# A change to a kernel

A Trainium2 kernel in raw Bass. Each change is traced through the code before it is run; then its result is given, and at the end why.

## The inputs

From the reference program:

~~~python
kernel_name = 'mk_prb_d2_jaxref_r8_6b1a92'
~~~

The reference program's inputs, by name, type and shape:

~~~text
L0_attn_hidden_states: float32 [2, 1024, 256]
L0_attn_W_qkvz: float32 [256, 12288]
L0_attn_W_ba: float32 [256, 64]
L0_attn_conv_w: float32 [8192, 4]
L0_attn_dt_bias: float32 [32]
L0_attn_A_log: float32 [32]
L0_attn_norm_w: float32 [128]
L0_attn_W_out: float32 [4096, 256]
L0_ffn_W_r: float32 [8, 256]
L0_ffn_b_r: float32 [8]
L0_ffn_W1: float32 [1024, 256]
L0_ffn_b1: float32 [1024]
L0_ffn_W2: float32 [256, 1024]
L0_ffn_b2: float32 [256]
L0_ffn_A1: float32 [8, 8, 256]
L0_ffn_B1: float32 [8, 1024, 8]
L0_ffn_A2: float32 [8, 8, 1024]
L0_ffn_B2: float32 [8, 256, 8]
L1_attn_Wq: float32 [16, 256]
L1_attn_Wk: float32 [16, 256]
L1_attn_Wog: float32 [256, 256]
L1_attn_Wig: float32 [256, 256]
L1_attn_Wo: float32 [256, 256]
L1_attn_g_norm_w: float32 [256]
L1_ffn_w_gate: float32 [256, 1024]
L1_ffn_w_up: float32 [256, 1024]
L1_ffn_w_down: float32 [1024, 256]
~~~

## The kernel

This version passes the check below. Parts that the changes do not touch are left out, as marked.

~~~python
from contextlib import ExitStack, contextmanager
import concourse.bass as bass
from concourse import mybir
F32 = mybir.dt.float32
U32 = mybir.dt.uint32
ALU = mybir.AluOpType
ACT = mybir.ActivationFunctionType
AX = mybir.AxisListType
P = 128
B, T, D = 2, 1024, 256
KT = D // P
C = T // P
NT = B * C
HK, HV, DK = 16, 32, 128
U = 4
STEPS = HK * C
# ... lines 17 to 23 stand in the diff
    def __init__(self, i, off):
        self.i, self.off = i, off
        self.live = i is not None or 0 <= off < STEPS
        self.c = off % C
    def count(self, own, per):
        return own if self.i is None else per * self.i + own
    def at(self, scale=1, add=0):
        return self.count(scale * self.off + add, scale * SLOTS)
    def done(self, back=0):
        return self.at(1, 1 - back)
    def pairs(self, scale=1, add=0):
        return self.count(scale * (self.off // 2) + add, scale * SLOTS // 2)
    def head(self, scale=1, add=0):
        return self.count(scale * (self.off // C) + add, scale * SLOTS // C)
# ... lines 38 to 40 left out
    def back(self, lag):
        return Step(self.i, self.k - lag)
# ... lines 43 to 45 left out
def phase_semaphores(nc):
    held = []
    def new(name):
        held.append(nc.alloc_semaphore(name))
# ... lines 50 to 53 left out
def masks(nc, ctx):
    sb = lambda n, s, d=F32: ctx.enter_context(nc.sbuf_tensor(n, s, d))
    m = {
        "ident": sb("ident", [P, P]),
        "le": sb("le", [P, P]),
        "gt": sb("gt", [P, P]),
        "ones": sb("ones", [P, P]),
    }
    made = ctx.enter_context(nc.semaphore("masks_made"))
    m["made"] = made
    with nc.Block() as block:
        @block.gpsimd
        def _(pool):
            for k in ("ident", "le", "gt", "ones"):
                last = pool.memset(m[k][:], 0.0 if k == "ident" else 1.0)
            last.then_inc(made, 1)
            pool.wait_ge(made, 1)
            pool.affine_select(out=m["ident"][:], in_=m["ident"][:], compare_op=ALU.not_equal, fill=1.0,
                               base=0, pattern=[[-1, P]], channel_multiplier=1)
            pool.affine_select(out=m["le"][:], in_=m["le"][:], compare_op=ALU.is_ge, fill=0.0,
                               base=0, pattern=[[1, P]], channel_multiplier=-1)
            pool.affine_select(out=m["gt"][:], in_=m["gt"][:], compare_op=ALU.is_ge, fill=0.0,
# ... lines 76 to 82 stand in the diff
        sb = lambda n, sh, d=F32: ctx.enter_context(nc.sbuf_tensor(n, sh, d))
        ev = ctx.enter_context(phase_semaphores(nc))
        wkq, wv, ckq, cv, wkq_in, wv_in = (hd[k] for k in ("wkq", "wv", "ckq", "cv", "wkq_in", "wv_in"))
# ... lines 86 to 88 left out
        raw = [sb(f"raw{h}", [P, 2, B, 259]) for h in range(2)]
        conv = [sb(f"conv{h}", [P, 2, B, 256]) for h in range(2)]
        ykq = [sb(f"ykq{r}", [P, 2, B, 256]) for r in range(4)]
        yv = sb("yv", [P, 2, B, 256])
        gs = [sb(f"gs{r}", [P, NKIND, U]) for r in range(8)]
        ty = [sb(f"ty{r}", [P, 10, 4]) for r in range(8)]
# ... lines 95 to 101 stand in the diff
        kd = [sb(f"kd{r}", [P, U, P]) for r in range(RING)]
        vb = [sb(f"vb{r}", [P, U, P]) for r in range(RING)]
        Tp = [sb(f"Tp{r}", [P, 2, U, 64]) for r in range(2)]
        Wp = [sb(f"Wp{r}", [P, 2, U, 64]) for r in range(2)]
        Wf = sb("Wf", [P, U, P])
# ... lines 107 to 125 left out
        bank = [ctx.enter_context(nc.psum_tensor(f"bank{i}", [P, 512], F32)) for i in range(8)]
        bU = [b[:].rearrange("p (u n) -> p u n", u=U) for b in bank]
        bB = [b[:].rearrange("p (b n) -> p b n", b=B) for b in bank]
        bH = [b[:, 0:256].rearrange("p (u n) -> p u n", u=U) for b in bank]
        bG = [b[:, 256:512].rearrange("p (u n) -> p u n", u=U) for b in bank]
# ... lines 131 to 133 left out
        def units(d, first, n):
            return bass.AP(tensor=d.tensor, offset=first * UNIT, ap=[[P, P], [UNIT, n], [1, P]])
        def diagonal(d, a):
            return bass.AP(tensor=d.tensor, offset=a * 64 * (P + 1), ap=[[P, 64], [UNIT, 2 * U], [1, 64]])
        def blocks(d):
            return bass.AP(tensor=d.tensor, offset=0, ap=[[16 * (P + 1), 64], [P, 16], [1, 16]])
# ... lines 140 to 147 stand in the diff
        (xs_rdy, w1_rdy, w2_rdy, w3_rdy, t64_rdy, xs64_rdy, w64_rdy) = (ev(n) for n in (
            "xs_rdy", "w1_rdy", "w2_rdy", "w3_rdy", "t64_rdy", "xs64_rdy", "w64_rdy"))
        (tanh_rdy, zt_rdy, oq_rdy, ssq_rdy, exp_rdy, kd_rdy, vb_rdy, ssg_rdy, araw_rdy, braw_rdy, gT_rdy, gatn_rdy) = (
            ev(n) for n in ("tanh_rdy", "zt_rdy", "oq_rdy", "ssq_rdy", "exp_rdy", "kd_rdy", "vb_rdy", "ssg_rdy",
                            "araw_rdy", "braw_rdy", "gT_rdy", "gatn_rdy"))
        (acc_rdy, R_rdy, zz_rdy, y_rdy, Us_rdy, N_rdy, S_rdy, o_rdy, gat_rdy, attn_rdy) = (ev(n) for n in (
# ... lines 154 to 162 stand in the diff
        qk_mm, qk_out = ev("ln1_qk_mm"), ev("ln1_qk_out")
        lst = sb("ln1_stats", [P, NT, 6])
# ... lines 165 to 175 left out
        def ends(eng, s, sem, t, back=0):
            if s.i is None:
                wait(eng, sem, min(t.done(back), STEPS))
        def held(eng, val):
            if not isinstance(val, int):
                eng.to_reg(val)
            return val
        def wait(eng, sem, val):
            if not (isinstance(val, int) and val <= 0):
                eng.wait_ge(sem, val)
# ... lines 186 to 191 left out
        with nc.Block() as block:
            @block.sync
            def _(sp):
                wq = ins["L0_attn_W_qkvz"].rearrange("(k p) (h c) -> p k h c", p=P, h=HK)
                wo = ins["L0_attn_W_out"].rearrange("(h p) n -> p h n", p=P)
                cw = ins["L0_attn_conv_w"].rearrange("(n p) k -> p n k", p=P)
# ... lines 198 to 202 left out
                def weights(s):
# ... lines 204 to 207 left out
                    if t.c == 0 and not first:
                        free = held(sp, t.at(1, -1))
# ... lines 210 to 216 left out
                    if t.c == 1 and not first:
                        free = held(sp, t.at(1, -1))
                        sp.wait_ge(m["made"], 2)
                        wait(sp, y_rdy, free)
                        h = bass.ds(t.head(), 1)
                        sp.dma_start(wv[:], wq[:, :, h, 2 * P:4 * P]).then_inc(wv_in, 16)
                        sp.dma_start(cv[:], cw[:, bass.ds(t.head(2, 2 * HK), 2), :]).then_inc(wv_in, 16)
                    if t.c == 5:
                        free = held(sp, t.at(1, -5))
                        sp.wait_ge(m["made"], 2)
                        wait(sp, z_mm, free)
                        sp.dma_start(wz[:], wq[:, :, bass.ds(t.head(), 1), 4 * P:6 * P]).then_inc(wz_in, 16)
                    if t.c == 7:
                        free = held(sp, t.at(1, -7))
# ... lines 231 to 236 stand in the diff
                        return
                    rows, made, before, sent, solved = (held(sp, v) for v in (
                        t.pairs(ROWS, ROWS), t.pairs(1, 1), t.pairs(32), t.pairs(16, 16), t.at(1, -2)))
                    r = t.c // 2 % 2
                    sp.wait_ge(m["made"], 2)
                    wait(sp, row_rdy, rows)
# ... lines 243 to 245 left out
                    sp.wait_ge(m["made"], 2)
                    wait(sp, base_rdy, made)
# ... lines 248 to 260 left out
                def dump(s):
# ... lines 262 to 264 left out
                    made, read, sent, free = (held(sp, v) for v in (t.done(), t.pairs(16), t.at(16, 16), t.pairs()))
                    sp.wait_ge(m["made"], 2)
                    wait(sp, N_rdy, made)
                    wait(sp, blk_in, read)
                    sp.dma_start(units(nd, U * (t.c % 2), U), N[t.c % RING][:]).then_inc(n_out, 16)
                    if t.c % 2:
                        sp.wait_ge(m["made"], 2)
                        wait(sp, n_out, sent)
# ... lines 273 to 278 stand in the diff
                pipeline(sp, body)
                sp.wait_ge(t_in, 32 * PAIRS)
                sp.wait_ge(w_in, 32 * PAIRS)
            @block.gpsimd
            def _(pool):
# ... lines 284 to 287 left out
                pool.wait_ge(m["made"], 2)
# ... lines 289 to 298 left out
                def step_gates(s):
                    t = s.back(S_F - 1)
                    if not t.live:
                        return
                    pool.wait_ge(m["made"], 2)
# ... lines 304 to 313 stand in the diff
                        return
                    y = ty[t.c]
                    made, free = held(pool, t.done()), held(pool, t.done(6))
                    pool.wait_ge(m["made"], 2)
                    pool.wait_ge(ssq_rdy, made)
                    wait(pool, gatn_rdy, free)
                    pool.tensor_scalar(y[:, SSE, :], y[:, SSQ, :], 4e-6, None, ALU.add).then_inc(sse_rdy, 1)
                    pool.wait_ge(sse_rdy, t.done())
                    pool.tensor_tensor(y[:, NRM, :], y[:, SSE, :], mhalf[:], ALU.pow).then_inc(nrm_rdy, 1)
                    pool.wait_ge(nrm_rdy, t.done())
# ... lines 324 to 329 left out
                def causal(s):
                    t = s.back(S_F)
                    if not t.live:
                        return
                    pool.wait_ge(exp_rdy, t.done())
                    pool.tensor_tensor(ET[:], ET[:], le4[:], ALU.mult).then_inc(ET_rdy, 1)
# ... lines 336 to 385 left out
                def base_first(s):
                    t = s.back(S_F)
                    if not t.live or t.c % 2 == 0:
                        return
                    base_start(t)
                    for j in range(1, 6):
                        base_row(t, j)
                def base_rest(s):
# ... lines 394 to 398 left out
                    pool.wait_ge(m["made"], 2)
                    pool.wait_ge(row_rdy, t.pairs(ROWS, ROWS))
                    pool.tensor_copy(Wb[:], Tb[:].rearrange("p i c -> p c i")).then_inc(base_rdy, 1)
                def norm_scale(s):
                    c = last_chunk(s, S_E + 1)
                    if c is None or c >= C:
# ... lines 405 to 407 left out
                    pool.tensor_scalar(lrs[:, two], lmv[:, two, 1], LN_EPS, None, ALU.add).then_inc(ln_ve, 1)
# ... lines 409 to 421 stand in the diff
            def _(pe):
                pe.wait_ge(setup, 4)
                def state_in(s):
                    t = s.back(S_D)
# ... lines 426 to 485 left out
                def x64(s):
# ... lines 487 to 489 left out
                    T = Tp[t.c // 2 % 2][:, t.c % 2]
# ... lines 491 to 497 left out
                def w64(s):
# ... lines 499 to 506 left out
                    i.then_inc(w64_mm, 1)
                def front_tp(s):
# ... lines 509 to 512 left out
                    wait(pe, y_rdy, t.pairs(2, 1))
                    wait(pe, kd_rdy, t.done(1))
                    for j in range(2):
# ... lines 516 to 530 stand in the diff
                        return
                    y = kq_of(t)
                    wait(pe, N_rdy, t.done(1))
                    wait(pe, attn_rdy, t.done(1))
                    for b in range(B):
                        i = pe.matmul(bB[3][:, b], chunk(y, t, 0, b), y[:, :, b, (t.c % 2) * P:(t.c % 2 + 1) * P],
                                      start=True, stop=True)
                    i.then_inc(gram_mm, 1)
                def values(s):
# ... lines 540 to 548 left out
                    i.then_inc(v_tp, 1)
                def project(s, j):
# ... lines 551 to 554 left out
                    if t.c % 2:
                        pe.wait_ge(wv_in, t.head(32, 32))
                    else:
                        pe.wait_ge(wkq_in, t.head(64, 64))
                    if j:
# ... lines 560 to 566 stand in the diff
                        i = pe.matmul(bank[1 - j][:], w[:, k, j * P:(j + 1) * P],
                                      xnT[:, k, q * 512:(q + 1) * 512].rearrange("p (c b n) -> p b c n", c=2, b=B),
                                      start=(k == 0), stop=(k == KT - 1))
                    i.then_inc(pb_mm if j else pa_mm, 1)
                def zproj(s):
                    t = s.back(S_L)
                    if not t.live:
# ... lines 574 to 580 stand in the diff
                            n = 2 * t.c + b
                            i = pe.matmul(bB[1][:, b], xnT[:, k, n * P:(n + 1) * P], wz[:, k, :],
                                          start=(k == 0), stop=(k == KT - 1))
                    i.then_inc(z_mm, 1)
                def solve(s):
# ... lines 586 to 589 left out
                    pe.wait_ge(w64_rdy, t.done())
# ... lines 591 to 639 left out
                def low_rank(s):
# ... lines 641 to 645 left out
                    pe.wait_ge(N_rdy, STEPS)
# ... lines 647 to 654 left out
                def body(s):
                    front_tp(s)
# ... lines 657 to 663 stand in the diff
                    project(s, 0)
                    solve(s)
# ... lines 666 to 677 left out
            def _(act):
# ... lines 679 to 699 left out
                def from_state(s):
# ... lines 701 to 703 left out
                    act.wait_ge(qs_mm, t.done())
# ... lines 705 to 708 left out
                def norms(s):
                    t = s.back(S_F)
                    if not t.live:
                        return
                    act.wait_ge(kq_tp, t.done())
# ... lines 714 to 727 stand in the diff
                        return
                    act.wait_ge(gs_rdy, t.done())
                    wait(act, up_mm, t.done(RING))
# ... lines 731 to 733 left out
                def vscale(s):
# ... lines 735 to 737 left out
                    act.wait_ge(v_tp, t.done())
                    act.wait_ge(der_rdy, t.done())
                    wait(act, R_rdy, t.done(RING))
                    for u in range(U):
                        i = act.activation(vb[t.c % RING][:, u, :], bU[0][:, u], ACT.Copy,
                                           scale=ty[t.c][:, VS, u // 2:u // 2 + 1])
# ... lines 744 to 752 left out
                def evac(s, j):
# ... lines 754 to 757 left out
                    act.wait_ge(pb_mm if j else pa_mm, t.done())
                    act.wait_ge(halo_rdy, t.done())
                    wait(act, y_rdy, t.done(2))
                    act.activation(raw[h][:, j, :, 3:], bB[1 - j], ACT.Copy)
                    act.activation(conv[h][:, j], bB[1 - j], ACT.Copy,
                                   scale=(cv if h else ckq)[:, j, 3:4]).then_inc(braw_rdy if j else araw_rdy, 1)
                def xev64(s):
                    t = s.back(S_L + 1)
                    if not t.live:
# ... lines 767 to 772 stand in the diff
                        return
                    act.wait_ge(g_tp, t.done())
                    for b in range(B):
                        i = act.activation(gT[:].rearrange("p (h v) (b n) -> p b v h n", h=2, b=B)[:, b],
# ... lines 777 to 787 left out
                def norm_ev(s):
# ... lines 789 to 792 left out
                    act.activation(xnT[:, :, 256 * c:256 * c + 256], bank[2][:].rearrange("p (k n) -> p k n", k=KT),
                                   ACT.Copy).then_inc(ln_out, 1)
                def low_rank_ev(s):
# ... lines 796 to 799 left out
                    act.activation(l2["qk"][:, 2 * c:2 * c + 2, :].rearrange("p n d -> p (n d)"), bank[3][:, 0:64],
                                   ACT.Copy).then_inc(qk_out, 1)
                def body(s):
                    ztanh(s)
                    norms(s)
# ... lines 805 to 818 stand in the diff
            @block.vector
            def _(dve):
                dve.wait_ge(setup, 4)
                for h in (slice(0, 64), slice(64, P)):
# ... lines 823 to 834 stand in the diff
                        return
                    dve.wait_ge(out_mm, t.done())
                    a = acc[:, 2 * t.c:2 * t.c + 2, :].rearrange("p b d -> p (b d)")
                    dve.tensor_tensor(a, a, bank[0][:], ALU.add).then_inc(acc_rdy, 1)
                def norm_stats(s):
# ... lines 840 to 842 left out
                    dve.wait_ge(acc_rdy, STEPS - C + c + 1)
# ... lines 844 to 897 left out
                def add_w3(s):
# ... lines 899 to 901 left out
                    W, T = Wp[t.c // 2 % 2], Tp[t.c // 2 % 2][0:64, t.c % 2]
# ... lines 903 to 958 left out
                def output(s):
# ... lines 960 to 962 left out
                    dve.wait_ge(au_mm, t.done())
                    dve.wait_ge(oq_rdy, t.done())
                    wait(dve, gatn_rdy, t.done(1))
                    dve.tensor_tensor(gat[:], oq[:], bU[6], ALU.add).then_inc(o_rdy, 1)
                    dve.wait_ge(o_rdy, t.done())
# ... lines 968 to 994 stand in the diff
                    add_w2(s)
# ... lines 996 to 1004 stand in the diff
E8, RK, FFN = 8, 8, 1024
ER, FT = E8 * RK, FFN // P
GA = ER + E8
def routed_tiles(nc, ctx):
    sb = lambda n, sh, d=F32: ctx.enter_context(nc.sbuf_tensor(n, sh, d))
# ... lines 1010 to 1017 left out
def front(nc, ins, m, l2, r, hd, x, xn, xnT):
# ... lines 1019 to 1022 left out
    with ExitStack() as ctx:
        tmp = lambda n, sh, d=F32: ctx.enter_context(nc.sbuf_tensor(n, sh, d))
        sem = ctx.enter_context(phase_semaphores(nc))
# ... lines 1026 to 1067 left out
        with nc.Block() as block:
            @block.sync
            def _(sp):
# ... lines 1071 to 1092 left out
                cw = ins["L0_attn_conv_w"].rearrange("(n p) k -> p n k", p=P)
# ... lines 1094 to 1101 left out
            def _(pool):
# ... lines 1103 to 1124 left out
                pool.tensor_tensor(gtb[:], sb_[:], m["gt"][:], ALU.mult)
# ... lines 1126 to 1273 left out
            def _(v):
                over = lambda t: t.unsqueeze(2).broadcast_to([P, NT, E8])
                rows = lambda t: t[:].unsqueeze(1).broadcast_to([P, NT, E8])
# ... lines 1277 to 1333 left out
                v.tensor_tensor(rd[:], m["ident"][:].unsqueeze(1).broadcast_to([P, NT, P]),
                                rs[:].unsqueeze(2).broadcast_to([P, NT, P]), ALU.mult).then_inc(r_rd, 1)
                v.wait_ge(r_dve, 10)
                v.tensor_tensor(oh[:, 0], oh[:, 0], oh[:, 1], ALU.subtract).then_inc(r_self, 1)
                v.wait_ge(r_self, 2)
# ... lines 1339 to 1345 stand in the diff
        sb = lambda n, sh, d=F32: ctx.enter_context(nc.sbuf_tensor(n, sh, d))
        sem = ctx.enter_context(phase_semaphores(nc))
        xa = sb("xa", [P, NT, HK, 2])
        ab = sb("ab", [P, NT * HV])
        l1 = sb("l1", [P, NT * HV])
# ... lines 1351 to 1357 stand in the diff
        def of(arr, b):
            return arr.rearrange("p (c b kh v) -> p b kh c v", b=B, kh=HK, v=2)[:, b]
        NS = NT // 4
        h0 = [sb("f_h0", [P, FT, 512])[:], xn[:].rearrange("p n d -> p (n d)").rearrange("p (f t) -> p f t", t=512)]
# ... lines 1362 to 1365 left out
        psH = ctx.enter_context(nc.psum_tensor("psH", [P, 3, 512], F32))
        psB = ctx.enter_context(nc.psum_tensor("psB", [P, 2, 512], F32))
# ... lines 1368 to 1372 left out
        ba = psB[:].rearrange("p a (n h) -> p (a n) h", h=4 * HK)
        with nc.Block() as block:
            @block.tensor
            def _(pe):
                def gate_in():
# ... lines 1378 to 1382 left out
                    i.then_inc(ba_rdy, 1)
                def gate_sums():
                    pe.wait_ge(dve_rdy, 2)
# ... lines 1386 to 1391 stand in the diff
                    if g >= 3:
# ... lines 1393 to 1403 left out
                def down(n):
                    s, at = n // 4, n % 4 * P
# ... lines 1406 to 1428 left out
                for g in range(FT * NS + FT + 2):
# ... lines 1430 to 1437 left out
                        down(n)
                    if g == FT * NS + 1:
# ... lines 1440 to 1445 stand in the diff
                    s, f = g // FT, g % FT
                    if s >= 2 and f == 0:
                        act.wait_ge(u0_mm, 4 * (s - 1))
                        act.wait_ge(hb_rdy, FT * (s - 1))
                    act.wait_ge(up0_mm, g + 1)
                    act.activation(h0[s % 2][:, f, :], psH[:, g % 3, :], ACT.Gelu_apprx_tanh,
                                   bias=b1c[:, f:f + 1]).then_inc(h0_rdy, 1)
                    if s >= 2 and f == 0:
                        act.wait_ge(ub_mm, 4 * (s - 1))
                    act.activation(hb[s % 2][:, f, :], psH[:, g % 3, :], ACT.Copy).then_inc(base_rdy, 1)
                def second(g):
                    part = hb[g // FT % 2][:, g % FT, :]
                    act.wait_ge(s1_rdy, g + 1)
                    act.activation(part, part, ACT.Gelu_apprx_tanh, bias=b1c[:, g % FT:g % FT + 1]).then_inc(h1_rdy, 1)
                for g in range(FT * NS + 1):
                    if g < FT * NS:
                        first(g)
                    if g:
                        second(g - 1)
                act.wait_ge(ba_rdy, 1)
                act.activation(gth[:], ba.rearrange("p n (h q) -> p n h q", q=4)[:, :, :, 0:2], ACT.Tanh, scale=0.5)
                act.activation(na[:], alog[:], ACT.Exp).then_inc(act_rdy, 1)
                act.wait_ge(dve_rdy, 1)
                act.activation(ab[:], xa[:].rearrange("p n h q -> p (n h q)"), ACT.Abs).then_inc(act_rdy, 1)
                act.wait_ge(act_rdy, 2)
                act.activation(l1[:], ab[:], ACT.Exp, scale=-1.0).then_inc(act_rdy, 1)
# ... lines 1472 to 1481 stand in the diff
                    if n >= 2:
# ... lines 1483 to 1485 left out
                def sums(g):
# ... lines 1487 to 1490 left out
                    v.tensor_tensor(part, part, psB[:, g % 2, :], ALU.add).then_inc(s1_rdy, 1)
# ... lines 1492 to 1527 left out
                def gate_log():
                    v.wait_ge(act_rdy, 4)
                    v.scalar_tensor_tensor(out=l1[:], in0=xa[:].rearrange("p n h q -> p (n h q)"), scalar=0.0, in1=l1[:],
                                           op0=ALU.max, op1=ALU.add).then_inc(gate_self, 1)
                    v.wait_ge(gate_self, 1)
                    v.scalar_tensor_tensor(out=ga[:].rearrange("p (n h) -> p n h", n=NT),
                                           in0=l1[:].rearrange("p (n h) -> p n h", n=NT), scalar=-1.0,
                                           in1=na[:].rearrange("p (a h) -> p a h", a=1).broadcast_to([P, NT, HV]),
                                           op0=ALU.mult, op1=ALU.mult).then_inc(dve_rdy, 1)
                def gate_out():
                    gf = gth[:].rearrange("p n h q -> p (n h q)")
                    v.tensor_scalar(gf, gf, 1.0, 0.5, ALU.add, ALU.mult).then_inc(gate_self, 1)
# ... lines 1540 to 1549 stand in the diff
                for g in range(FT * NS + FT + 2):
                    n = (g - FT) // 2
# ... lines 1552 to 1572 left out
def second_layer(nc, ins, m, l2, x, xn, xnT, out):
    DQ, H2 = 16, 64
    F, FT = 1024, 8
    with ExitStack() as ctx:
        sb = lambda n, sh, d=F32: ctx.enter_context(nc.sbuf_tensor(n, sh, d))
        sem = ctx.enter_context(phase_semaphores(nc))
# ... lines 1579 to 1585 left out
        with ExitStack() as c2:
# ... lines 1587 to 1597 left out
            with nc.Block() as block:
                @block.sync
                def _(sp):
                    sp.dma_start(wg[:], ins["L1_ffn_w_gate"].rearrange("(k p) f -> p k f", p=P)).then_inc(wide_in, 16)
                    sp.dma_start(wu[:], ins["L1_ffn_w_up"].rearrange("(k p) f -> p k f", p=P)).then_inc(wide_in, 16)
                    sp.dma_start(wd[:], ins["L1_ffn_w_down"].rearrange("(t p) d -> p t d", p=P)).then_inc(wide_in, 16)
                @block.gpsimd
                def _(g):
                    g.memset(pk[:], 0.0).then_inc(pk_zero, 1)
                @block.tensor
                def _(pe):
                    pe.wait_ge(act_s, 3)
                    for j, w in enumerate((midb, leb, gtb)):
                        i = pe.matmul(psc[:, j, 0:256], w[:], gf[:].rearrange("p n d -> p (n d)"), start=True, stop=True)
                    i.then_inc(pe_s, 1)
                    pe.wait_ge(dve_s, 8)
                    for n in range(NT):
                        i = pe.matmul(psg[0:2 * DQ, n:n + 1], gfB[:, n, :], m["ones"][:, 0:1], start=True, stop=True)
                    i.then_inc(pe_s, 1)
                @block.scalar
                def _(a):
                    a.wait_ge(dve_s, 2)
                    a.activation(q[:], q[:], ACT.Exp)
                    a.activation(k[:], k[:], ACT.Tanh, scale=0.5).then_inc(act_s, 1)
                    a.wait_ge(dve_s, 6)
                    a.activation(gf[:], k[:], ACT.Exp).then_inc(act_s, 1)
                    a.wait_ge(act_s, 2)
                    a.activation(gf[:], gf[:], ACT.Ln, bias=1.0).then_inc(act_s, 1)
                    a.wait_ge(pe_s, 1)
                    v = lambda j: psc[:, j, 0:256].rearrange("p (n d) -> p n d", d=DQ)
                    a.activation(ex[:, 0], v(0), ACT.Exp, scale=-1.0)
                    a.activation(ex[:, 1], v(0), ACT.Exp)
                    a.activation(ex[:, 2], v(1), ACT.Exp, scale=-1.0)
                    a.activation(ex[:, 3], v(2), ACT.Exp, scale=-1.0).then_inc(act_s, 1)
                    a.wait_ge(pe_s, 2)
                    a.activation(GL[:], psg[0:2 * DQ, 0:NT], ACT.Exp, scale=-1.0).then_inc(act_s, 1)
                @block.vector
                def _(v):
                    bc = lambda t: t[:].unsqueeze(2).broadcast_to([P, NT, DQ])
                    v.tensor_reduce(mx[:], qk[:, :, 0:DQ], AX.X, ALU.max)
                    v.tensor_copy(k[:], qk[:, :, DQ:]).then_inc(dve_s, 1)
                    v.wait_ge(dve_s, 1)
                    v.tensor_tensor(q[:], qk[:, :, 0:DQ], bc(mx), ALU.subtract).then_inc(dve_s, 1)
                    v.wait_ge(act_s, 1)
                    v.tensor_reduce(sm[:], q[:], AX.X, ALU.add).then_inc(dve_s, 1)
                    v.wait_ge(dve_s, 3)
                    v.reciprocal(sm[:], sm[:]).then_inc(dve_s, 1)
                    v.wait_ge(dve_s, 4)
                    v.tensor_tensor(q[:], q[:], bc(sm), ALU.mult).then_inc(dve_s, 1)
                    kf = k[:].rearrange("p n d -> p (n d)")
                    v.tensor_scalar(kf, kf, 1.0, 0.5, ALU.add, ALU.mult).then_inc(dve_s, 1)
                    v.memset(gfB[:], 0.0).then_inc(dve_s, 1)
                    v.wait_ge(dve_s, 7)
                    v.wait_ge(act_s, 3)
                    v.tensor_copy(gfB[0:H2, :, 0:DQ], gf[0:H2])
                    v.tensor_copy(gfB[H2:P, :, DQ:], gf[H2:P]).then_inc(dve_s, 1)
                    v.wait_ge(act_s, 4)
                    v.wait_ge(pk_zero, 1)
                    v.tensor_tensor(pk[:, :, 0:DQ], q[:], ex[:, 0], ALU.mult)
                    v.tensor_tensor(pk[:, :, DQ:2 * DQ], k[:], ex[:, 1], ALU.mult)
                    for b, r in enumerate((slice(0, H2), slice(H2, P))):
                        v.tensor_tensor(pk[r, :, 32 + DQ * b:48 + DQ * b], q[r], ex[r, 2], ALU.mult)
                        i = v.tensor_tensor(pk[r, :, 64 + DQ * b:80 + DQ * b], k[r], ex[r, 3], ALU.mult)
                    i.then_inc(dve_s, 1)
# ... lines 1662 to 1664 left out
        at = sb("at", [P, P])
# ... lines 1666 to 1675 left out
        on = [sb(f"a_on{r}", [P, D]) for r in range(2)]
# ... lines 1677 to 1688 left out
        bG = [ctx.enter_context(nc.psum_tensor(f"t_G{i}", [P, 512], F32)) for i in range(2)]
        bU, bH, bY, bT, bA, bO = (ctx.enter_context(nc.psum_tensor("t_" + i, [P, 512], F32)) for i in (
# ... lines 1691 to 1695 left out
        g_mm, u_mm, th_rdy, hg_rdy, h_rdy, hTa_rdy = ([sem(f"sp_{n}{i}") for i in range(2)] for n in (
            "g_mm", "u_mm", "th_rdy", "hg_rdy", "h_rdy", "hT_rdy"))
# ... lines 1698 to 1704 left out
        def wait(eng, s, val):
            if val > 0:
                eng.wait_ge(s, val)
        with nc.Block() as block:
            @block.sync
            def _(sp):
                for n in range(OUT_AT - 1, NT, OUT_AT):
                    sp.wait_ge(x_rdy, n + 1)
                    t = slice(n + 1 - OUT_AT, n + 1)
                    for b in range(B):
                        sp.dma_start(out[b].rearrange("(n q) d -> q n d", q=H2)[:, t], x[H2 * b:H2 * b + H2, t]).then_inc(x_out, 16)
                sp.wait_ge(x_out, 32 * (NT // OUT_AT))
            @block.gpsimd
            def _(g):
                g.memset(S[:], 0.0)
                g.memset(mh[:], -0.5)
                g.memset(d1[:], 0.0)
                for j in range(4):
                    i = g.memset(thr[:, j:j + 1], 2.0 - j)
                i.then_inc(init, 1)
                for n in range(NT):
                    g.wait_ge(s1_rdy, n + 1)
                    g.tensor_tensor(rs[:], s1[:], mh[:], ALU.pow).then_inc(rs_rdy, 1)
# ... lines 1728 to 1883 left out
            def _(v):
# ... lines 1885 to 1917 left out
                def causal(n):
                    v.wait_ge(a_mm, n + 1)
                    wait(v, o_mm, n)
                    v.tensor_tensor(at[:], bA[:, 0:P], leb[:], ALU.mult).then_inc(at_rdy, 1)
# ... lines 1922 to 1961 left out
def build(nc, ins, out):
    with ExitStack() as ctx:
        sb = lambda n, sh, d=F32: ctx.enter_context(nc.sbuf_tensor(n, sh, d))
        m = masks(nc, ctx)
        x = sb("x", [P, NT, D])
        xnT = sb("xnT", [P, KT, NT * P])
        xn = sb("xn", [P, NT, D])
        l2 = {
# ... lines 1970 to 1975 left out
            "midb": sb("midb", [P, P]),
# ... lines 1977 to 1990 stand in the diff
    "L0_attn_W_qkvz",
# ... lines 1992 to 2018 left out
def kernel(**inputs):
# ... lines 2020 to 2024 left out
    arrays, ins = {}, {}
    for name in _INS:
        a = _np.ascontiguousarray(inputs[name])
        arrays[f"in_{name}_dram"] = a
        ins[name] = nc.dram_tensor(f"in_{name}_dram", a.shape, _mybir.dt.from_np(a.dtype), kind="ExternalInput").ap()
# ... lines 2030 to 2033 left out
~~~

## The check

Each version is built for the chip and then run in the instruction-level simulator with its race detector on. The run must end, and the outputs must be finite and agree with the reference within bounds. A version can fail by a data race, a semaphore race, a deadlock, NaN or inf, wrong values, a read of memory that it has not written, or a refusal by the build. The simulator fills memory that was never written with NaN and refuses most reads of bytes that still belong to an earlier tile.

## Change 1, to the kernel above

~~~diff
--- before.py
+++ after.py
@@ -17,7 +17,7 @@
 PAIRS = STEPS // 2
 SLOTS = 16
 NKIND = 6
-G, BETA, NGAM, GAM, DEC, GLAST = range(NKIND)
+CUM, BETA, NGAM, GAM, DEC, GLAST = range(NKIND)
 UNIT = P * (P + 1)
 LN_EPS = 1e-5
 class Step:
@@ -76,7 +76,7 @@
                                base=-1, pattern=[[-1, P]], channel_multiplier=1).then_inc(made, 1)
             pool.wait_ge(made, 2)
     return m
-def delta_rule(nc, ins, m, l2, hd, acc, xn, xnT, gates):
+def delta_rule(nc, ins, m, l2, hd, acc, xn, xnT, gates, rows):
     S_P, S_S, S_F, S_L, S_D, S_E = 0, 1, 2, 5, 6, 7
     RING = 4
     with ExitStack() as ctx:
@@ -95,7 +95,7 @@
         SSQ, SSE, NRM, NN, VS, CC, SSG, O1, O2, SC = range(10)
         mhalf = sb("mhalf", [P, 4])
         le4 = sb("le4", [P, U, P])
-        gtri = sb("gtri", [P, U, P])
+        rowb = [sb(f"rowb{r}", [P, U, P]) for r in range(2)]
         ET = sb("ET", [P, U, P])
         N = [sb(f"N{r}", [P, U, P]) for r in range(RING)]
         attn = [sb(f"attn{r}", [P, U, P]) for r in range(RING)]
@@ -140,8 +140,8 @@
         (setup, wz_in, wo_in, nw_in, tz_in, n_out, blk_in, t_out, t_in, w_out, w_in) = (ev(n) for n in (
             "setup", "wz_in", "wo_in", "nw_in", "tz_in", "n_out", "blk_in", "t_out", "t_in", "w_out",
             "w_in"))
-        (pa_mm, pb_mm, z_mm, kq_tp, v_tp, gram_mm, dt_mm, ks_mm, qs_mm, u_mm, up_mm, au_mm, g_tp, out_mm) = (
-            ev(n) for n in ("pa_mm", "pb_mm", "z_mm", "kq_tp", "v_tp", "gram_mm", "dt_mm", "ks_mm", "qs_mm", "u_mm",
+        (pa_mm, pb_mm, z_mm, kq_tp, v_tp, gram_mm, ks_mm, qs_mm, u_mm, up_mm, au_mm, g_tp, out_mm) = (
+            ev(n) for n in ("pa_mm", "pb_mm", "z_mm", "kq_tp", "v_tp", "gram_mm", "ks_mm", "qs_mm", "u_mm",
                             "up_mm", "au_mm", "g_tp", "out_mm"))
         (x16_mm, w1_mm, w2_mm, w3_mm, x64_mm, w64_mm) = (ev(n) for n in (
             "x16_mm", "w1_mm", "w2_mm", "w3_mm", "x64_mm", "w64_mm"))
@@ -154,9 +154,10 @@
             "acc_rdy", "R_rdy", "zz_rdy", "y_rdy", "Us_rdy", "N_rdy", "S_rdy", "o_rdy", "gat_rdy", "attn_rdy"))
         tap_a = {k: ev(f"tap{k}a_rdy") for k in (2, 1, 0)}
         tap_b = {k: ev(f"tap{k}b_rdy") for k in (2, 1, 0)}
-        (gs_rdy, gtri_rdy, ET_rdy, halo_rdy, sse_rdy, nrm_rdy, nn_rdy, der_rdy, o1_rdy, o2_rdy, o3_rdy, sc_rdy) = (
-            ev(n) for n in ("gs_rdy", "gtri_rdy", "ET_rdy", "halo_rdy", "sse_rdy", "nrm_rdy", "nn_rdy", "der_rdy",
+        (gs_rdy, ET_rdy, halo_rdy, sse_rdy, nrm_rdy, nn_rdy, der_rdy, o1_rdy, o2_rdy, o3_rdy, sc_rdy) = (
+            ev(n) for n in ("gs_rdy", "ET_rdy", "halo_rdy", "sse_rdy", "nrm_rdy", "nn_rdy", "der_rdy",
                             "o1_rdy", "o2_rdy", "o3_rdy", "sc_rdy"))
+        rowb_in, rel_rdy = [ev(f"rowb{r}_in") for r in range(2)], ev("rel_rdy")
         base_in, tmp_rdy, row_rdy, base_rdy = ev("base_in"), ev("tmp_rdy"), ev("row_rdy"), ev("base_rdy")
         ln_st, ln_mv, ln_ve, ln_rs, ln_xn, ln_tp, ln_out = (ev("ln1_" + n) for n in (
             "st", "mv", "ve", "rs", "xn", "tp", "out"))
@@ -231,6 +232,17 @@
                         sp.wait_ge(m["made"], 2)
                         wait(sp, out_mm, free)
                         sp.dma_start(wout[:], wo[:, bass.ds(t.head(2), 2), :]).then_inc(wo_in, 16)
+                def decays(s):
+                    t = s.back(S_F - 2)
+                    if not t.live:
+                        return
+                    free = held(sp, t.done(2))
+                    sp.wait_ge(m["made"], 2)
+                    sp.wait_ge(hd["rows_out"], 16)
+                    wait(sp, exp_rdy, free)
+                    sp.dma_start(rowb[t.c % 2][:].rearrange("p (b v) n -> p b (v n)", b=B),
+                                 rows[t.c, :, bass.ds(t.head(), 1), :].rearrange("b h n -> b (h n)").partition_broadcast(P)
+                                 ).then_inc(rowb_in[t.c % 2], 16)
                 def base_out(s):
                     t = s.back(4)
                     if not t.live or t.c % 2:
@@ -273,6 +285,7 @@
                         wait(sp, base_rdy, free)
                         sp.dma_start(Bk[:], blocks(nd)).then_inc(blk_in, 16)
                 def body(s):
+                    decays(s)
                     weights(s)
                     base_out(s)
                     dump(s)
@@ -304,10 +317,6 @@
                     wait(pool, S_rdy, t.done(8))
                     pool.tensor_copy(gs[t.c][:].rearrange("p k u -> p (k u)"),
                                      gflat[:, bass.ds(t.at(NKIND * U), NKIND * U)]).then_inc(gs_rdy, 1)
-                    pool.wait_ge(gs_rdy, t.done())
-                    wait(pool, dt_mm, t.done(1))
-                    pool.tensor_tensor(gtri[:], le4[:], gs[t.c][:, G, :].unsqueeze(2).broadcast_to([P, U, P]),
-                                       ALU.mult).then_inc(gtri_rdy, 1)
                 def derive(s):
                     t = s.back(S_F)
                     if not t.live:
@@ -409,13 +418,13 @@
                     pool.wait_ge(ln_ve, c + 1)
                     pool.tensor_tensor(lrs[:, two], lrs[:, two], mhalf[:, 0:2], ALU.pow).then_inc(ln_rs, 1)
                 def body(s):
+                    step_gates(s)
+                    causal(s)
                     derive(s)
-                    causal(s)
                     halo(s)
                     base_rest(s)
-                    step_gates(s)
+                    base_first(s)
                     out_scale(s)
-                    base_first(s)
                     norm_scale(s)
                 pipeline(pool, body)
             @block.tensor
@@ -516,15 +525,6 @@
                         for b in range(B):
                             i = pe.transpose(bU[2][:, 2 * j + b], chunk(y, t, j, b), m["ident"][:])
                     i.then_inc(kq_tp, 1)
-                def decay(s):
-                    t = s.back(S_F)
-                    if not t.live:
-                        return
-                    pe.wait_ge(gtri_rdy, t.done())
-                    wait(pe, zz_rdy, t.done(4))
-                    ends(pe, s, araw_rdy, t, -1)
-                    pe.matmul(bank[1][:], m["gt"][:], gtri[:].rearrange("p u n -> p (u n)"), start=True,
-                              stop=True).then_inc(dt_mm, 1)
                 def causal(s):
                     t = s.back(S_F)
                     if not t.live:
@@ -560,7 +560,7 @@
                         wait(pe, vb_rdy, t.done(2))
                         ends(pe, s, braw_rdy, t, 1)
                     else:
-                        wait(pe, exp_rdy, t.done(2))
+                        wait(pe, zz_rdy, min(t.done(6), STEPS) if t.i is None else t.done(6))
                         ends(pe, s, araw_rdy, t, 1)
                     q = t.c // 2
                     for k in range(KT):
@@ -574,7 +574,6 @@
                         return
                     pe.wait_ge(wz_in, t.head(16, 16))
                     wait(pe, araw_rdy, min(t.done(-S_L), STEPS) if t.i is None else t.done(-S_L))
-                    ends(pe, s, exp_rdy, t, S_F - S_L)
                     ends(pe, s, zz_rdy, t, 1)
                     for b in range(B):
                         for k in range(KT):
@@ -657,7 +656,6 @@
                     state_in(s)
                     x64(s)
                     x16(s)
-                    decay(s)
                     causal(s)
                     w1(s)
                     w64(s)
@@ -714,14 +712,24 @@
                     for q in range(4):
                         i = act.activation(junk[:, q, :], bU[2][:, q], ACT.Square, accum_out=ty[t.c][:, SSQ, q:q + 1])
                     i.then_inc(ssq_rdy, 1)
+                def clamp(s):
+                    t = s.back(S_F - 1)
+                    if not t.live:
+                        return
+                    act.wait_ge(rowb_in[t.c % 2], t.pairs(16, 16))
+                    act.wait_ge(gs_rdy, t.done())
+                    for u in range(U):
+                        i = act.activation(rowb[t.c % 2][:, u, :], rowb[t.c % 2][:, u, :], ACT.Relu, scale=-1.0,
+                                           bias=gs[t.c][:, CUM, u:u + 1])
+                    i.then_inc(rel_rdy, 1)
                 def expo(s):
-                    t = s.back(S_F)
-                    if not t.live:
-                        return
-                    act.wait_ge(dt_mm, t.done())
+                    t = s.back(S_F - 1)
+                    if not t.live:
+                        return
+                    act.wait_ge(rel_rdy, t.done())
                     wait(act, N_rdy, t.done(1))
                     wait(act, attn_rdy, t.done(1))
-                    act.activation(ET[:], bU[1], ACT.Exp).then_inc(exp_rdy, 1)
+                    act.activation(ET[:], rowb[t.c % 2][:], ACT.Exp, scale=-1.0).then_inc(exp_rdy, 1)
                 def kdec(s):
                     t = s.back(S_F)
                     if not t.live:
@@ -767,6 +775,12 @@
                         return
                     act.wait_ge(x64_mm, t.done())
                     act.activation(Xs64[64:], bG[4][64:], ACT.Copy, scale=-1.0).then_inc(xs64_rdy, 1)
+                def wev64(s):
+                    t = s.back(S_L + 1)
+                    if not t.live:
+                        return
+                    act.wait_ge(w64_mm, t.done())
+                    act.activation(Wf[0:64, :, 64:], bG[5][0:64], ACT.Copy).then_inc(w64_rdy, 1)
                 def gtev(s):
                     t = s.back(S_E)
                     if not t.live:
@@ -805,14 +819,16 @@
                     silu(s)
                     from_state(s)
                     xev64(s)
-                    expo(s)
                     normed(s)
+                    wev64(s)
                     evac(s, 0)
                     vscale(s)
                     kdec(s)
                     evac(s, 1)
+                    clamp(s)
                     squares(s)
                     gtev(s)
+                    expo(s)
                     low_rank_ev(s)
                     norm_ev(s)
                 pipeline(act, body)
@@ -823,12 +839,6 @@
                     i = dve.tensor_copy(mkP[h], mkX[h, h])
                 i.then_inc(setup, 1)
                 dve.wait_ge(setup, 5)
-                def add_w64(s):
-                    t = s.back(S_D)
-                    if not t.live:
-                        return
-                    dve.wait_ge(w64_mm, t.done())
-                    dve.tensor_copy(Wf[0:64, :, 64:], bG[5][0:64]).then_inc(w64_rdy, 1)
                 def accumulate(s):
                     t = s.back(S_E + 1)
                     if not t.live:
@@ -968,27 +978,27 @@
                     dve.wait_ge(zz_rdy, t.done())
                     dve.tensor_tensor(gat[:].rearrange("p u n -> p (u n)"), gat[:].rearrange("p u n -> p (u n)"),
                                       zz[:].rearrange("p b n -> p (b n)"), ALU.mult).then_inc(gat_rdy, 1)
-                def taps(s, j):
+                def taps(s):
                     t = s.back(S_P)
                     if not t.live:
                         return
                     h = t.c % 2
                     cw = cv if h else ckq
-                    done = tap_b if j else tap_a
-                    dve.wait_ge(braw_rdy if j else araw_rdy, t.done())
+                    dve.wait_ge(araw_rdy, t.done())
+                    dve.wait_ge(braw_rdy, t.done())
                     for k in (2, 1, 0):
-                        if k < 2:
-                            dve.wait_ge(done[k + 1], t.done())
-                        dve.scalar_tensor_tensor(out=conv[h][:, j], in0=raw[h][:, j, :, k:k + 256],
-                                                 scalar=cw[:, j, k:k + 1], in1=conv[h][:, j], op0=ALU.mult,
-                                                 op1=ALU.add).then_inc(done[k], 1)
+                        for j, done in enumerate((tap_a, tap_b)):
+                            if k < 2:
+                                dve.wait_ge(done[k + 1], t.done())
+                            dve.scalar_tensor_tensor(out=conv[h][:, j], in0=raw[h][:, j, :, k:k + 256],
+                                                     scalar=cw[:, j, k:k + 1], in1=conv[h][:, j], op0=ALU.mult,
+                                                     op1=ALU.add).then_inc(done[k], 1)
                 def body(s):
                     gate(s)
                     accumulate(s)
                     rhs(s)
                     xev16(s)
                     silu(s)
-                    add_w64(s)
                     add_w1(s)
                     strict(s)
                     uscale(s)
@@ -996,9 +1006,8 @@
                     update(s)
                     output(s)
                     attention(s)
-                    taps(s, 0)
                     add_w3(s)
-                    taps(s, 1)
+                    taps(s)
                     norm_apply(s)
                     norm_stats(s)
                 pipeline(dve, body)
@@ -1339,7 +1348,7 @@
                 for q in range(2):
                     v.tensor_tensor(sel[:, :, q, :], oh[:, 1 - q], over(topw[:]), ALU.mult)
                 v.wait_ge(r_rd, 1)
-def routed_loop(nc, ins, m, r, x, xn, xnT, gates):
+def routed_loop(nc, ins, m, r, hd, x, xn, xnT, gates, rows):
     w1T, w2A, b1c, b2r, b1a, b1d, b2m, topw, wsum, sel, z1T, rb, wba, dtb, alog, xnS = (r[k] for k in (
         "w1T", "w2A", "b1c", "b2r", "b1a", "b1d", "b2m", "topw", "wsum", "sel", "z1T", "rb", "wba", "dtb", "alog", "xnS"))
     with ExitStack() as ctx:
@@ -1351,7 +1360,9 @@
         gth = sb("gth", [P, NT, HK, 2])
         na = sb("na", [P, HV])
         ga = sb("g_all", [P, NT * HV])
-        ba_rdy, act_rdy, dve_rdy, cum_rdy, gate_self = (sem("g_" + n) for n in ("ba", "act", "dve", "cum", "self"))
+        ba_rdy, act_rdy, dve_rdy, cum_rdy, turned_rdy, gate_self = (
+            sem("g_" + n) for n in ("ba", "act", "dve", "cum", "turned", "self"))
+        turned = xn[:, 0:2, :].rearrange("p n d -> p (n d)")
         steps = gates[:].rearrange("p (kh c) k u -> p kh c k u", c=C)
         def into(kind, b):
             return steps[:, :, :, kind, 2 * b:2 * b + 2]
@@ -1386,6 +1397,11 @@
                     pe.wait_ge(base_rdy, FT * NS)
                     for j, w in enumerate(("le", "gt", "ones")):
                         i = pe.matmul(psH[:, j, :], m[w][:], ga[:], start=True, stop=True)
+                    i.then_inc(cum_rdy, 1)
+                def gate_rows():
+                    pe.wait_ge(act_rdy, 5)
+                    for q in range(4):
+                        i = pe.transpose(psB[:, 0, q * P:(q + 1) * P], ab[:, q * P:(q + 1) * P], m["ident"][:])
                     i.then_inc(cum_rdy, 1)
                 def up(g):
                     s, f = g // FT, g % FT
@@ -1440,6 +1456,7 @@
                         gate_in()
                     if n == NT - 1 and g % 2 == 1:
                         gate_sums()
+                gate_rows()
             @block.scalar
             def _(act):
                 def first(g):
@@ -1472,10 +1489,18 @@
                 act.wait_ge(act_rdy, 3)
                 act.activation(l1[:], l1[:], ACT.Ln, bias=1.0).then_inc(act_rdy, 1)
                 act.wait_ge(cum_rdy, 1)
+                act.activation(ab[:], psH[:, 0, :], ACT.Copy).then_inc(act_rdy, 1)
                 for j, kind in enumerate((GAM, DEC, GLAST)):
                     for b in range(B):
                         i = act.activation(into(kind, b), of(psH[:, j, :], b), ACT.Exp)
                 i.then_inc(act_rdy, 1)
+                act.wait_ge(cum_rdy, 2)
+                act.activation(turned, psB[:, 0, :], ACT.Copy).then_inc(turned_rdy, 1)
+            @block.sync
+            def _(sp):
+                sp.wait_ge(turned_rdy, 1)
+                sp.dma_start(rows.rearrange("(q c) b h (v n) -> (c b h v) q n", q=4, v=2),
+                             turned.rearrange("p (q n) -> p q n", q=4)).then_inc(hd["rows_out"], 16)
             @block.vector
             def _(v):
                 def start_sum(n):
@@ -1540,10 +1565,12 @@
                     v.wait_ge(gate_self, 2)
                     v.wait_ge(dve_rdy, 2)
                     for b in range(B):
-                        v.tensor_copy(into(G, b), of(ga[:], b))
                         v.tensor_copy(into(BETA, b), of(gf, b))
                 def gate_end():
                     v.wait_ge(act_rdy, 5)
+                    for b in range(B):
+                        v.tensor_copy(into(CUM, b), of(ab[:], b))
+                    v.wait_ge(act_rdy, 6)
                     v.tensor_scalar(gates[:, :, NGAM, :], gates[:, :, GAM, :], -1.0, None, ALU.mult)
                     v.memset(steps[:, :, C - 1, DEC:GLAST + 1, :], 0.0).then_inc(gate_self, 1)
                     v.wait_ge(gate_self, 3)
@@ -1977,14 +2004,16 @@
         }
         with ExitStack() as c2:
             gates = c2.enter_context(nc.sbuf_tensor("gates", [P, STEPS, NKIND, U], F32))
+            rows = nc.dram_tensor("decay_rows", (C, B, HK, 2 * P), F32, kind="Internal").ap()
             hd = {k: c2.enter_context(nc.sbuf_tensor(k, sh, F32)) for k, sh in (
                 ("wkq", [P, KT, 256]), ("wv", [P, KT, 256]), ("ckq", [P, 2, 4]), ("cv", [P, 2, 4]))}
             hd["wkq_in"], hd["wv_in"] = nc.alloc_semaphore("wkq_in"), nc.alloc_semaphore("wv_in")
+            hd["rows_out"] = nc.alloc_semaphore("rows_out")
             with ExitStack() as c3:
                 r = routed_tiles(nc, c3)
                 front(nc, ins, m, l2, r, hd, x, xn, xnT)
-                routed_loop(nc, ins, m, r, x, xn, xnT, gates)
-            delta_rule(nc, ins, m, l2, hd, x, xn, xnT, gates)
+                routed_loop(nc, ins, m, r, hd, x, xn, xnT, gates, rows)
+            delta_rule(nc, ins, m, l2, hd, x, xn, xnT, gates, rows)
         second_layer(nc, ins, m, l2, x, xn, xnT, out)
 _INS = [
     "L0_attn_hidden_states",
~~~

### Trace

1. Hunks in order.
 - Kind 0 is renamed `G` to `CUM`; `delta_rule` gains `rows`.
 - `gtri` goes; two `rowb` [P,4,128] tiles come.
 - `dt_mm` and `gtri_rdy` go; `rowb_in[2]` and `rel_rdy` come.
 - SP gains `decays`, placed first in its body.
 - Pool loses the gtri product, and its body is reordered (`step_gates`, `causal`, `derive`, ..., `base_first`, `out_scale`).
 - PE loses `decay` (bank 1); `project` j=0 now waits on `zz_rdy`; `zproj` loses one wait.
 - ACT gains `clamp` and `wev64`; `expo` moves to lag 1 and reads `rowb`.
 - DVE loses `add_w64`; `taps` is merged and placed after `add_w3`.
 - `routed_loop`: `ab` is reused for the cumulative sum, transposed into bank psB[0], copied to `turned` (part of `xn`) and sent by DMA to DRAM `rows`. `act_rdy` and `cum_rdy` gain counts.
 - `build` allocates `rows` and `rows_out`.

2. Gate counts. `act_rdy` runs: gth/na 1, Abs 2, Exp 3, Ln 4, the new Copy of psH[:,0] 5, the six Exps 6. `gate_end` waits 5, copies `ab` to CUM, then waits 6 before using GAM and zeroing DEC/GLAST. PE `gate_rows` waits 5. `cum_rdy` is 1 from `gate_sums` and 2 from `gate_rows`; ACT's Copy needs only 1, so there is no cycle. Does the Copy overwrite an `ab` still being read? Its reader, the Exp into `l1`, had to finish before `act.wait_ge(act_rdy, 3)`. Closed.

3. psB[:,0] as transpose target. Its `ba` values are read by the Tanh before `act_rdy` 1 and apparently by the maker of `xa`, whose lines are left out. The Abs waits `dve_rdy` 1, and count 5 lies behind both. Earlier `sums` readers lie before `gate_in` overwrote the banks. Four 128-column fp32 transposes fill one 2 KiB bank, and nothing accumulates there afterwards. Closed.

4. `turned` is the first 512 columns of `xn`, the f=0 slot of `h0[1]`. Its last readers are PE matmuls of `down` for the last slab. `gate_rows` follows the loop, and the Trainium skill states matmuls complete in program order. ACT's copy waits `cum_rdy` 2. A later write of `xn` by `norm_apply` comes after final accumulation, which depends on `decays`, and that waits `rows_out` 16. The DMA's read is therefore over.

5. Layout. A column of `ab` is c*64+b*32+kh*2+v. Column q*128+p has c=2q+c', p=(c' b h v). In `rows` (8,2,16,256) the strides are c' 8192, b 4096, h 256, v 128: one partition stride of 128, with q stride 16384. The rearrangement merges exactly. `decays` reads `rows[c, :, h, :]` as [2,256], broadcast on partitions to `p b (v n)`, so u=2b+v. `into(CUM,b)` writes u=2b..2b+1. They agree.

6. Values. `le[j,i]` is 1 for i>=j, so psH[:,0] is the inclusive cumulative sum at token i. `clamp` gives relu(cum_p - cum_n); `expo` gives exp(-that), i.e. exp(cum_n - cum_p) for n>=p. Elsewhere it gives 1 when decay is non-positive, and `le4` zeroes it. The removed gt^T·(le·g) summed g over p<k<=n, the same quantity. Relu is in every activation set per the Trainium skill. Closed on value.

7. `rowb` ring. Step t writes `rowb[t%2]` after `exp_rdy` >= t-1, so exp of t-2 has completed. t=0 and 1 skip the wait; t=2 needs 1; the last, 127, needs 126. `clamp` waits `pairs(16,16)`: 16 for t=0,1; 32 for t=2,3; 1024 for t=126,127. Only one DMA per parity semaphore can be in flight. `clamp` at ACT body s uses the DMA issued in SP body s-1. The in-place Relu is guarded by `rel_rdy` before `expo`. Closed.

8. `gs` without Pool's own wait. Does `derive` read `gs` of step s-2 too early? The reordered body runs `causal` first, waiting `exp_rdy` >= t+1; that `expo` followed `clamp`, which waited `gs_rdy` >= t+1. The order is carried. Slot reuse after eight steps waits `S_rdy`, which lies behind the step's N and hence its exp.

9. ET reuse. `expo` t waits `N_rdy` and `attn_rdy` >= t, so step t-1's uses are over. In ACT body s this needs DVE `strict(s)` and `attention(s)` for step s-2. These need Pool `causal(s)`, fed by `expo(s-1)`. `taps(s)` follows them on DVE but waits only for `evac(s,1)`, which precedes `expo(s)` on ACT. No cycle there.

10. Bank 1. `project(s,0)` writes after `zz_rdy` >= s-5, so step s-6 is consumed; the last z written was step s-6 by `zproj(s-1)`. `zproj(s)` waits `araw_rdy` >= s+1, so `evac(s,0)` has read. In the tail, `ends(pe, s, zz_rdy, t, 1)` orders consecutive z products. Removing `decay` leaves no unordered writer.

11. `wev64`. It has lag 6, as `add_w64` had (S_D=6). `solve` waits `w64_rdy`. Rewriting `Wf` for the next step follows `w64_mm`, which follows the previous `solve` in PE order. ACT may write SBUF from PSUM, so the operands are legal. Question: DVE formerly waited `w64_mm` before `add_w1`; can DVE now read bank 5 while PE `w64` writes or ACT reads it? The bank and partitions of w1, and the waits in `w64`, are left out. The Trainium skill makes a same-bank, same-quadrant overlap an error. This remains a possible conflict.

12. Pool now runs `base_first(s)` before `out_scale(s)`. `base_first` presumably waits on the block DMA after `dump(s)`, which needs `N_rdy` of step s-2 from DVE `strict(s)`. `strict` precedes `output` on DVE, and PE `causal` precedes `solve`. SP `weights(s)` precedes `dump(s)` and at c=7 waits `out_mm`. Whether that count can depend on `out_scale(s)` turns on lags left out. No cycle appears in the printed lines.

13. `taps` merged. Both evacuations are waited for; each k waits its own `done[k+1]`; j=0 and j=1 touch disjoint slices. `add_w3` moving before it needs nothing from these taps, whose results feed `silu`. Closed.

14. Weighing. Layout, counts, the `rowb` ring and the bank 1 hand-over close. The riskiest new access is the DMA into `rowb`, closed by `wait(sp, exp_rdy, free)` and `act.wait_ge(rowb_in[t.c % 2], ...)`. Residual doubts are a bank 5 overlap first, then a cycle through the reordered Pool body; neither is shown. The forecast is a pass.

Verdict before the run: it passes the check (chance of passing: 73 in 100).

### Result

The version passed the check. It also gave the right result on a Trainium2 chip.

## Why change 1 passed

A near version failed with a semaphore race:

~~~text
SemaphoreRace: Activation (I-9651) waits for semaphore $180 rowb_in >= 16, which can be met by SP (I-2014) (incremented it to 16) and also by SP (I-2017) (incremented it to 32): on hardware the wait may pass after either.
~~~

From that version to this one:

~~~diff
--- before.py
+++ after.py
@@ -158,5 +158,5 @@
             ev(n) for n in ("gs_rdy", "ET_rdy", "halo_rdy", "sse_rdy", "nrm_rdy", "nn_rdy", "der_rdy",
                             "o1_rdy", "o2_rdy", "o3_rdy", "sc_rdy"))
-        rowb_in, rel_rdy = ev("rowb_in"), ev("rel_rdy")
+        rowb_in, rel_rdy = [ev(f"rowb{r}_in") for r in range(2)], ev("rel_rdy")
         base_in, tmp_rdy, row_rdy, base_rdy = ev("base_in"), ev("tmp_rdy"), ev("row_rdy"), ev("base_rdy")
         ln_st, ln_mv, ln_ve, ln_rs, ln_xn, ln_tp, ln_out = (ev("ln1_" + n) for n in (
@@ -243,5 +243,5 @@
                     sp.dma_start(rowb[t.c % 2][:].rearrange("p (b v) n -> p b (v n)", b=B),
                                  rows[t.c, :, bass.ds(t.head(), 1), :].rearrange("b h n -> b (h n)").partition_broadcast(P)
-                                 ).then_inc(rowb_in, 16)
+                                 ).then_inc(rowb_in[t.c % 2], 16)
                 def base_out(s):
                     t = s.back(4)
@@ -717,5 +717,5 @@
                     if not t.live:
                         return
-                    act.wait_ge(rowb_in, t.at(16, 16))
+                    act.wait_ge(rowb_in[t.c % 2], t.pairs(16, 16))
                     act.wait_ge(gs_rdy, t.done())
                     for u in range(U):
~~~

The easiest break was the completion count of the `rowb` loads. `decays` waits `exp_rdy` at `t.done(2)`, that is t-1. For t=0 and t=1 the values are -1 and 0, so no wait is issued and two loads can be in flight.

The near version counted both on one `rowb_in`, with `act.wait_ge(rowb_in, t.at(16, 16))`. The message says a wait for 16 can be met by SP (I-2014) or SP (I-2017); these are likely the loads of t=0 and t=1. The rule is the checker's, in the message. The Trainium skill's DMA page agrees: two DMAs in flight on one semaphore can fill each other's count, so each in-flight slot needs its own.

Here `.then_inc(rowb_in[t.c % 2], 16)` pairs with `t.pairs(16, 16)`. On one parity, load t+2 waits `exp_rdy` >= t+1. That Exp follows `rel_rdy`, and the Relus follow the wait for load t's full count. At most one load per semaphore is therefore in flight: 16 serves t=0 or t=1, 32 serves t=2 or 3, and 1024 serves t=126 or 127. The same `exp_rdy` wait keeps a load off a tile still being read.

The trace in hindsight. Step 7 decided it: "Only one DMA per parity semaphore can be in flight", with counts 16, 32 and 1024 that recount correctly.

Step 9 is false in "waits only for evac(s,1)": `taps` also waits `araw_rdy` from `evac(s, 0)` and its own `done[k+1]`. Step 13 is false in "each k waits its own `done[k+1]`": `if k < 2` exempts k=2. Neither changes the finding.

Steps 3, 4, 8, 9, 10, 11 and 12 rest partly on left-out lines or guessed lags. The two open doubts, a bank 5 overlap in step 11 and a Pool cycle in step 12, did not show in the simulator, nor on the chip, which gave the right result.

To carry over. When a change adds a double-buffered DMA load, check for each wait on a completion semaphore that every increment it does not count is ordered after the wait or after the increments it counts; at most one load in flight per semaphore, as here, is one way to get this.
